# A change to a kernel

A Trainium2 kernel in raw Bass. Each change is traced through the code before it is run; then its result is given, and at the end why.

## The inputs

From the reference program:

~~~python
kernel_name = 'mk_audio_tower_d2_tok_audfeat768_r4_f1310f'
~~~

The reference program's inputs, by name, type and shape:

~~~text
x: float32 [16, 512, 192]
L0_tok_w_qkv: float32 [576, 192]
L0_tok_b_qkv: float32 [576]
L0_tok_w_proj: float32 [192, 192]
L0_tok_b_proj: float32 [192]
L0_attn_qkv_w: float32 [576, 192]
L0_attn_qkv_b: float32 [576]
L0_attn_qkv_B: float32 [576, 192]
L0_attn_proj_w: float32 [192, 192]
L0_attn_proj_b: float32 [192]
L0_attn_proj_B: float32 [192, 192]
L0_ffn_ln1_g: float32 [192]
L0_ffn_ln1_b: float32 [192]
L0_ffn_qkv_w: float32 [192, 576]
L0_ffn_proj_w: float32 [192, 192]
L0_ffn_proj_b: float32 [192]
L0_ffn_ln2_g: float32 [192]
L0_ffn_ln2_b: float32 [192]
L0_ffn_gate_w: float32 [192, 8]
L0_ffn_gate_b: float32 [8]
L0_ffn_w1: float32 [8, 192, 768]
L0_ffn_b1: float32 [8, 768]
L0_ffn_w2: float32 [8, 768, 192]
L0_ffn_b2: float32 [8, 192]
L1_attn_w_qkv: float32 [576, 192]
L1_attn_w_proj: float32 [192, 192]
L1_attn_b_proj: float32 [192]
L1_ffn_w1: float32 [768, 192]
L1_ffn_b1: float32 [768]
L1_ffn_w2: float32 [192, 768]
L1_ffn_b2: float32 [192]
~~~

## The kernel

This version passes the check below. Parts that the changes do not touch are left out, as marked.

~~~python
from contextlib import ExitStack
import numpy as np
import concourse.bass as bass
from concourse import mybir
from concourse.alu_op_type import AluOpType as ALU
ACT = mybir.ActivationFunctionType
F32 = mybir.dt.float32
BF16 = mybir.dt.bfloat16
I32 = mybir.dt.int32
U32 = mybir.dt.uint32
X = mybir.AxisListType.X
P = 128
B = 16
N_IN = 512
C = 192
HEADS = 12
HD = C // HEADS
STRIDE = 4
# ... lines 19 to 21 left out
GROUPS = 3
# ... lines 23 to 26 left out
TG = 512
# ... lines 28 to 30 left out
OT_REG = 0.1
SINKHORN_ITERS = 10
DIAG_VAL = 1000.0
Q_EPS = 1e-8
# ... lines 35 to 58 left out
OFFSET = {}
# ... lines 60 to 64 left out
def build(nc, x, packed, w1, w2, out):
    with ExitStack() as ctx:
# ... lines 67 to 69 left out
        def shared(name):
            part, _, stage = name.partition("_")
# ... lines 72 to 76 left out
        def after(name, n):
            return sem(name), n + B * shared(name)[1]
        def sem(name):
            name = shared(name)[0]
            if name not in sems:
                sems[name] = ctx.enter_context(nc.semaphore(name))
            return sems[name]
        ps = [ctx.enter_context(nc.psum_tensor(f"ps{s}", [P, 4, 512], F32)) for s in range(STREAMS)]
        consts = sb("consts", [P, PACKED])
        def const(name):
            at, rows, cols = OFFSET[name]
# ... lines 88 to 91 left out
        identb = sb("identb", [P, P], BF16)
        diag_off = sb("diag_off", [P, GROUPS, P], BF16)
        diag_one = sb("diag_one", [P, P])
# ... lines 95 to 118 left out
        neg_reg = sb("neg_reg", [P, 1])
# ... lines 120 to 127 left out
        bufs = []
# ... lines 129 to 178 left out
        def dve_stats(dve, part, s, n, keep):
            b = bufs[s]
            nc.vector.bn_stats(b.stats[:, 0:6], b.t1).then_inc(sem(f"{part}_stats"), 1)
            nc.vector.tensor_copy(keep, b.t1).then_inc(sem(f"{part}_kept"), 1)
            dve.wait_ge(*after(f"{part}_stats", n))
            nc.vector.tensor_scalar(allstats[:, bass.ds(n - 1, 1), :].rearrange("p o c -> p (o c)"),
                                    b.stats[:, 0:6], 1.0, None, ALU.mult).then_inc(sem(f"{part}_mv"), 1)
        def rsqrt_steps(y, v, t):
            yield lambda: nc.vector.tensor_scalar(y.bitcast(I32), v.bitcast(I32), -0.5, 1597463007.0,
                                                  ALU.mult, ALU.add)
            for _ in range(3):
                yield lambda: nc.vector.tensor_tensor(t, y, y, ALU.mult)
                yield lambda: nc.vector.scalar_tensor_tensor(out=t, in0=t, scalar=-0.5, in1=v, op0=ALU.mult,
                                                             op1=ALU.mult)
                yield lambda: nc.vector.scalar_tensor_tensor(out=y, in0=t, scalar=1.5, in1=y, op0=ALU.add,
                                                             op1=ALU.mult)
        def dve_normalize(dve, pre, s, n, src, dst):
            nc.vector.tensor_scalar(dst, src, meanvar[:, bass.ds(n - 1, 1), 0:1].rearrange("p o c -> p (o c)"),
                                    rstd[:, bass.ds(n - 1, 1)], ALU.subtract, ALU.mult).then_inc(
                                        sem(f"{pre}_xn"), 1)
        def pe_turn(pe, wait, done, s, n, src, bank):
            pe.wait_ge(*after(wait, n))
            for c in range(2):
                last = nc.tensor.transpose(ps[s][0:HC, bank, c * P:(c + 1) * P],
                                           src[:, c * HC:(c + 1) * HC], ident[:, :])
            last.then_inc(sem(done), 1)
        def act_turned(act, wait, done, s, n, dst, bank, gain=None, bias=None):
            act.wait_ge(*after(wait, n))
            if gain is None:
                nc.scalar.activation(dst, ps[s][0:HC, bank, 0:2 * P].rearrange("p (c n) -> p c n", c=2),
                                     ACT.Copy).then_inc(sem(done), 1)
                return
            for c in range(2):
                last = nc.scalar.activation(dst[:, c, :], ps[s][0:HC, bank, c * P:(c + 1) * P], ACT.Identity,
                                            bias=bias[:, c:c + 1], scale=gain[:, c:c + 1])
            last.then_inc(sem(done), 1)
        def at_pe_qkv(pe, pre, s, n, w):
            pe.wait_ge(*after(f"{pre}_xT", n))
            xT = bufs[s].xT
            for c in range(2):
                nc.tensor.matmul(ps[s][:, 0, 0:2 * C], xT[:, c, 0:P], w[:, c, 0:2 * C],
                                 start=(c == 0), stop=(c == 1))
            for c in range(2):
                last = nc.tensor.matmul(ps[s][:, 1, 0:C], xT[:, c, 0:P], w[:, c, 2 * C:3 * C],
                                        start=(c == 0), stop=(c == 1))
            last.then_inc(sem(f"{pre}_qkv"), 1)
        def dve_split_v(dve, pre, s, n):
            b = bufs[s]
            nc.vector.tensor_copy(b.v_hi, b.v_ext[:, 0:HEADS, :]).then_inc(sem(f"{pre}_vhi"), 1)
            dve.wait_ge(*after(f"{pre}_vhi", n))
            nc.vector.tensor_tensor(b.v_lo, b.v_ext[:, 0:HEADS, :], b.v_hi, ALU.subtract)
        def at_dve_qkv(dve, pre, s, n, bias):
            b = bufs[s]
            dve.wait_ge(*after(f"{pre}_qkv", n))
            qk = ps[s][:, 0, 0:2 * C].rearrange("p (h d) -> p h d", d=HD)
            v = ps[s][:, 1, 0:C].rearrange("p (h d) -> p h d", d=HD)
            if bias is None:
                nc.vector.tensor_copy(b.qk_pad[:, 0:2 * HEADS, 0:HD], qk)
                last = nc.vector.tensor_copy(b.v_ext[:, 0:HEADS, 0:HD], v)
            else:
                bv = bias.rearrange("p (h d) -> p h d", d=HD)
                nc.vector.tensor_tensor(b.qk_pad[:, 0:2 * HEADS, 0:HD], qk, bv[:, 0:2 * HEADS, :], ALU.add)
                last = nc.vector.tensor_tensor(b.v_ext[:, 0:HEADS, 0:HD], v, bv[:, 2 * HEADS:, :], ALU.add)
# ... lines 242 to 244 left out
        def at_pe_turn_qk(pe, pre, s, n):
            pe.wait_ge(*after(f"{pre}_pad", n))
            b = bufs[s]
            for g in range(2 * GROUPS):
# ... lines 249 to 251 left out
        def at_act_qk(act, pre, s, n):
            b = bufs[s]
            act.wait_ge(*after(f"{pre}_qkturned", n))
            flat = ps[s][:, 0:2, :].rearrange("p b n -> p (b n)")
            nc.scalar.activation(b.kT[:, :, 0, :], flat[:, GROUPS * P:2 * GROUPS * P].rearrange(
                "p (g n) -> p g n", g=GROUPS), ACT.Copy)
            nc.scalar.activation(b.qT, flat[:, 0:GROUPS * P].rearrange("p (g n) -> p g n", g=GROUPS),
# ... lines 259 to 264 stand in the diff
        def score_view(s):
            return ps[s][:, :, 0:GROUPS * P].rearrange("p j (g k) -> p j g k", g=GROUPS)
        def at_pe_scores(pe, pre, s, n):
            b = bufs[s]
            pe.wait_ge(*after(f"{pre}_qkT", n))
            for h in HEAD_ORDER:
                g, r = h // 4, 32 * (h % 4)
                last = nc.tensor.matmul(ps[s][:, h % 4, g * P:(g + 1) * P], b.qT[r:r + HD, g, :],
                                        b.kT[r:r + HD, g, 0, :], start=True, stop=True)
            last.then_inc(sem(f"{pre}_scores"), 1)
        def dve_softmax_shift(dve, wait, pre, s, n, sc, a, g, keys):
            b = bufs[s]
            dve.wait_ge(*after(wait, n))
            for k in range(a):
                last = nc.vector.tensor_reduce(b.mx[:, k * g:(k + 1) * g], sc[:, k], X, ALU.max)
# ... lines 280 to 282 left out
            for k in range(a):
                last = nc.vector.tensor_tensor(p4[:, k], sc[:, k],
                                               b.mx[:, k * g:(k + 1) * g].unsqueeze(2).to_broadcast([P, g, keys]),
                                               ALU.subtract)
            last.then_inc(sem(f"{pre}_shifted"), 1)
        def act_exp(act, pre, s, n):
            act.wait_ge(*after(f"{pre}_shifted", n))
            nc.scalar.activation(bufs[s].p, bufs[s].p, ACT.Exp, scale=SCALE).then_inc(sem(f"{pre}_probs"), 1)
# ... lines 291 to 296 left out
        def act_probs(act, pre, s, n):
            act.wait_ge(*after(f"{pre}_pturned", n))
            nc.scalar.activation(bufs[s].pT[:, 0:8 * P],
                                 ps[s][:, 0:2, :].rearrange("p b n -> p (b n)"),
                                 ACT.Copy).then_inc(sem(f"{pre}_pT_a"), 1)
        def dve_probs(dve, pre, s, n):
            dve.wait_ge(*after(f"{pre}_pturned", n))
            nc.vector.tensor_copy(bufs[s].pT[:, 8 * P:12 * P], ps[s][:, 2, :]).then_inc(sem(f"{pre}_pT_b"), 1)
# ... lines 305 to 308 left out
        def at_dve_probs(dve, pre, s, n):
            dve.wait_ge(*after(f"{pre}_pT_hi", n))
            nc.vector.tensor_tensor(bufs[s].pT_lo, ps[s][:, 0:3, :].rearrange("p b n -> p (b n)"),
                                    bufs[s].pT_hi, ALU.subtract).then_inc(sem(f"{pre}_pT_lo"), 1)
# ... lines 313 to 323 left out
        def dve_softmax_norm(dve, pre, s, n, at=0):
# ... lines 325 to 327 left out
            nc.vector.reciprocal(b.rec[:, :], o[:, :, HD]).then_inc(sem(f"{pre}_rec"), 1)
# ... lines 329 to 332 left out
        def pe_project(pe, pre, s, n, w):
            pe.wait_ge(*after(f"{pre}_onT", n))
            for c in range(2):
                last = nc.tensor.matmul(ps[s][:, 1, 0:C], bufs[s].onT[:, c, :], w[:, c, :],
                                        start=(c == 0), stop=(c == 1))
            last.then_inc(sem(f"{pre}_proj"), 1)
# ... lines 339 to 354 left out
        def _(sp):
            sp.dma_start(consts[:, :], packed[:, :]).then_inc(sem("consts_loaded"), 16)
            for s in range(STREAMS):
                sp.dma_start(bufs[s].xT, x[s]).then_inc(sem(f"tok_x{s}"), 16)
# ... lines 359 to 398 left out
        def _(pool):
            nc.gpsimd.memset(ident[:, :], 0.0).then_inc(sem("mask_zero"), 1)
            nc.gpsimd.memset(identb[:, :], 0.0).then_inc(sem("mask_zero"), 1)
            nc.gpsimd.memset(diag_off[:, :, :], 0.0).then_inc(sem("mask_zero"), 1)
            nc.gpsimd.memset(diag_one[:, :], 0.0).then_inc(sem("mask_zero"), 1)
# ... lines 404 to 436 left out
        def _(pe):
# ... lines 438 to 442 left out
            def tok_qk(s, n, dma):
                pe.wait_ge(sem(f"tok_x{s}"), dma)
                xT = bufs[s].xT
                for part in range(2):
                    o = tiles(s, 2 * part, STRIDE)
                    for t in range(STRIDE):
                        for c in range(2):
                            cols = slice(t, N_IN, STRIDE) if part == 0 else slice(t * P, (t + 1) * P)
# ... lines 451 to 453 left out
                    last.then_inc(sem(f"tok_{'qk'[part]}"), 1)
# ... lines 455 to 473 left out
            def tok_scores(s, n, half):
# ... lines 475 to 489 left out
                last.then_inc(sem(f"tok{half}_scores"), 1)
            def tok_pv(s, n, half):
                b = bufs[s]
                pe.wait_ge(*after(f"tok{half}_pT_a", n))
                pe.wait_ge(*after(f"tok{half}_pT_b", n))
                pT = b.pT.rearrange("p (l h n) -> p l h n", l=6, h=2)
# ... lines 496 to 504 left out
                last.then_inc(sem(f"tok{half}_pv" if half == 0 else "tok_pv"), 1)
            with pe.Fori(0, B - STREAMS + 1, STREAMS) as i:
# ... lines 507 to 515 left out
                both(lambda s, n: pe_project(pe, "tok", s, n, tok_pw), i + 1)
                pe.wait_ge(sem("tok_h"), i + STREAMS)
            for pre, w, pw in (("at", chunks("at_w"), chunks("at_pw")), ("ff", chunks("ff_w"), chunks("ff_pw"))):
                with pe.Fori(0, B - STREAMS + 1, STREAMS) as i:
                    both(lambda s, n: pe_turn(pe, f"{pre}_xn", f"{pre}_xturned", s, n, bufs[s].xn, 0), i + 1)
# ... lines 521 to 525 left out
                    both(lambda s, n: pe_turn(pe, f"{pre}_on", f"{pre}_oturned", s, n, bufs[s].on, 0), i + 1)
                    both(lambda s, n: pe_project(pe, pre, s, n, pw), i + 1)
            with pe.Fori(0, B - STREAMS + 1, STREAMS) as i:
                both(lambda s, n: pe_turn(pe, "ff2_xn", "ff2_xturned", s, n, bufs[s].xn, 0), i + 1)
                def gate(s, n):
                    pe.wait_ge(*after("ff2_xT", n))
                    for c in range(2):
                        last = nc.tensor.matmul(ps[s][:, 1, 0:EXPERTS], bufs[s].xT[:, c, 0:P],
# ... lines 534 to 537 left out
            with pe.Fori(0, B - STREAMS + 1, STREAMS) as i:
# ... lines 539 to 542 left out
                def bias2(s, n):
                    pe.wait_ge(*after("moe_cwT", n))
                    nc.tensor.matmul(ps[s][:, 1, 0:C], bufs[s].onT[0:EXPERTS, 0, :], const("b2"),
# ... lines 546 to 549 left out
            with pe.Fori(0, EXPERTS - 1, 2) as e:
                for k in range(2):
                    pe.wait_ge(sem(f"moe_w1_{k}"), e * 8 + 16)
                    pe.wait_ge(sem(f"moe_w2_{k}"), e * 8 + 16)
                    for g in range(NG):
                        moe_up(pe, e, k, g)
                        if g > 0:
# ... lines 557 to 588 stand in the diff
                if it == 0:
                    pe.wait_ge(*after("l1_kernel_lo", n))
                else:
                    pe.wait_ge(sem("l1_xlo"), halfs(n, it - 1))
                for k in range(HEADS):
                    for part in (b.hi, b.lo):
                        last = nc.tensor.matmul(ps[s][:, 3, SUMS + 2 * k:SUMS + 2 * k + 2],
                                                part[:, k * P:(k + 1) * P], b.x_parts[:, k, :],
                                                start=(part is b.hi), stop=(part is b.lo))
                last.then_inc(sem("l1_sums"), 1)
            def l1_turn_u(s, n):
# ... lines 600 to 608 stand in the diff
            def l1_turn_max(s, n):
                pe.wait_ge(*after("l1_rowmax", n))
                nc.tensor.transpose(ps[s][0:HEADS, 3, 0:P], bufs[s].stats12, ident[:, :]).then_inc(
                    sem("l1_maxturned"), 1)
            def l1_spread_max(s, n):
# ... lines 614 to 660 stand in the diff
            p0 = ps[0]
            pe.wait_ge(sem("q_wmax"), 1)
            for c in range(2):
                last = nc.tensor.transpose(p0[0:HC, 3, c * P:(c + 1) * P], wmax[:, c * HC:(c + 1) * HC], ident[:, :])
            last.then_inc(sem("q_wmaxturned"), 1)
# ... lines 666 to 678 left out
            for c in range(2):
                for m in range(HT):
                    nc.tensor.transpose(tb[0:HC, c, m * P:(m + 1) * P], w1_q[:, m, c * HC:(c + 1) * HC],
                                        identb[:, :])
            for c in range(2):
                for m in range(HT):
                    last = nc.tensor.transpose(tb[:, 2 + m // 3, (m % 3) * C + c * HC:(m % 3) * C + (c + 1) * HC],
                                               w2_q[:, c, m * P:(m + 1) * P], identb[0:HC, 0:HC])
# ... lines 687 to 726 left out
        def _(act):
# ... lines 728 to 739 left out
            for pre in ("at", "ff"):
                with act.Fori(0, B - STREAMS + 1, STREAMS) as i:
                    gain, bias = (const("ln1_g"), const("ln1_b")) if pre == "ff" else (None, None)
                    both(lambda s, n: act_turned(act, f"{pre}_xturned", f"{pre}_xT", s, n,
                                                 bufs[s].xT[:, :, 0:P], 0, gain, bias), i + 1)
# ... lines 745 to 747 left out
                    both(lambda s, n: act_turned(act, f"{pre}_oturned", f"{pre}_onT", s, n, bufs[s].onT, 0), i + 1)
            with act.Fori(0, B - STREAMS + 1, STREAMS) as i:
                both(lambda s, n: act_turned(act, "ff2_xturned", "ff2_xT", s, n, bufs[s].xT[:, :, 0:P], 0,
                                             const("ln2_g"), const("ln2_b")), i + 1)
                def keep(s, n):
                    act.wait_ge(*after("ff2_xT", n))
                    for c in range(2):
                        last = nc.scalar.activation(featT[:, c, bass.ds((i + s) * P, P)],
                                                    bufs[s].xT[:, c, 0:P], ACT.Copy)
# ... lines 757 to 760 left out
            nc.scalar.activation(gw[:, :, 1:2], gw[:, :, 3:4], ACT.Exp).then_inc(sem("moe_gapexp"), 1)
            with act.Fori(0, B - STREAMS + 1, STREAMS) as i:
                def cwT(s, n):
                    act.wait_ge(*after("moe_cwturned", n))
                    nc.scalar.activation(bufs[s].onT[0:EXPERTS, 0, :], ps[s][0:EXPERTS, 0, 0:P],
# ... lines 766 to 768 left out
            with act.Fori(0, EXPERTS - 1, 2) as e:
                for k in range(2):
# ... lines 771 to 773 left out
                    for g in range(NG):
                        act.wait_ge(sem("moe_out"), e * B + k * B + g * 4 + 4)
                        for m in range(HT):
                            act.wait_ge(sem("moe_hidden"), e * (NG * HT) + k * NG * HT + g * HT + m + 1)
                            nc.scalar.activation(he[g % 2][:, m, :], ps[0][:, (g * HT + m) % 4, :], ACT.Gelu,
                                                 bias=b1cur[:, k, m:m + 1]).then_inc(
# ... lines 780 to 795 stand in the diff
                                     ACT.Copy).then_inc(sem("l1_uT"), 1)
            def probs(s, n):
                act.wait_ge(*after("l1_z", n))
                nc.scalar.activation(bufs[s].hi, bufs[s].pT, ACT.Exp).then_inc(sem("l1_probs_hi"), 1)
                act.wait_ge(*after("l1_probs_hi", n))
                nc.scalar.activation(bufs[s].pT, bufs[s].pT, ACT.Exp).then_inc(sem("l1_probs"), 1)
# ... lines 802 to 815 stand in the diff
                    act.wait_ge(*after("q_xturned", n))
                    for c in range(2):
                        last = nc.scalar.activation(featT[:, c, bass.ds((i + s) * P, P)],
                                                    ps[s][0:HC, 0, c * P:(c + 1) * P], ACT.Copy)
# ... lines 820 to 822 left out
            for g in range(NG):
                for m in range(HT):
                    k = g * HT + m
                    act.wait_ge(sem("q_up"), k + 1)
                    nc.scalar.activation(gelu_out[:, m, g * TG:(g + 1) * TG], ps[k % 8 // 4][:, k % 4, :],
                                         ACT.Gelu, bias=const("q_b1")[:, m:m + 1],
                                         scale=small[:, 48 + m:49 + m]).then_inc(sem("q_gelu"), 1)
        @block.vector
        def _(dve):
            for s in range(STREAMS):
                nc.vector.memset(bufs[s].qk_pad, 0.0).then_inc(sem("pads_ready"), 1)
                nc.vector.memset(bufs[s].v_ext, 1.0).then_inc(sem("pads_ready"), 1)
            nc.vector.memset(neg_reg[:, :], -1.0 / OT_REG).then_inc(sem("pads_ready"), 1)
# ... lines 836 to 843 left out
            def residual(pre, s, n, h, bias):
                dve.wait_ge(*after(f"{pre}_proj", n))
                nc.vector.tensor_tensor(bufs[s].t1, ps[s][:, 1, 0:C], bias, ALU.add).then_inc(sem(f"{pre}_biased"), 1)
                dve.wait_ge(*after(f"{pre}_biased", n))
                nc.vector.tensor_tensor(bufs[s].t1, h, bufs[s].t1, ALU.add).then_inc(sem(f"{pre}_h"), 1)
            tok_b = const("tok_b")
            def tok_pool(s, n):
                dve.wait_ge(*after("tok_q", n))
                q4 = ps[s][:, 0:2, :].rearrange("p b n -> p (b n)").rearrange("p (t n) -> p n t", t=STRIDE)
                nc.vector.tensor_reduce(bufs[s].xn, q4[:, 0:C, :], X, ALU.max).then_inc(sem("tok_pooled"), 1)
# ... lines 854 to 875 left out
            def tok_qT(s, n):
                dve.wait_ge(*after("tok_turned", n))
                nc.vector.tensor_copy(bufs[s].qT, ps[s][:, 3, 0:GROUPS * P].rearrange(
                    "p (g n) -> p g n", g=GROUPS)).then_inc(sem("tok_qT"), 1)
            with dve.Fori(0, B - STREAMS + 1, STREAMS) as i:
# ... lines 881 to 890 left out
                def tok_out(s, n):
                    dve.wait_ge(*after("tok_proj", n))
                    nc.vector.tensor_tensor(bufs[s].t1, ps[s][:, 1, 0:C], const("tok_pb"), ALU.add).then_inc(sem("tok_h"), 1)
# ... lines 894 to 896 left out
            def rstd_all(part):
                dve.wait_ge(*after(f"{part}_mv", B))
# ... lines 899 to 917 left out
            with dve.Fori(0, B - STREAMS + 1, STREAMS) as i:
                def own_residual(s, n):
                    nc.vector.tensor_scalar(bufs[s].t1, row(n),
                                            meanvar[:, bass.ds(n - 1, 1), 0:1].rearrange("p o c -> p (o c)"),
                                            rstd[:, bass.ds(n - 1, 1)], ALU.subtract, ALU.mult).then_inc(
# ... lines 923 to 927 left out
            with dve.Fori(0, B - STREAMS + 1, STREAMS) as i:
# ... lines 929 to 933 left out
                def ff_out(s, n):
# ... lines 935 to 937 left out
                    nc.vector.tensor_tensor(row(n), row(n), bufs[s].t1, ALU.add).then_inc(sem("ff_sum"), 1)
                both(ff_out, i + 1)
            rstd_all("n3")
            with dve.Fori(0, B - STREAMS + 1, STREAMS) as i:
                both(lambda s, n: dve_normalize(dve, "ff2", s, n, row(n, x3), bufs[s].xn), i + 1)
                def take_logits(s, n):
                    dve.wait_ge(*after("ff_logits", n))
                    nc.vector.tensor_tensor(logits[:, bass.ds(i + s, 1), :].rearrange("p o c -> p (o c)"),
                                            ps[s][:, 1, 0:EXPERTS], const("gate_b"), ALU.add).then_inc(
# ... lines 947 to 965 left out
            link(nc.vector.tensor_tensor(logits[:, :, :], ia, gidx[:, :, 1:2].to_broadcast([P, B, EXPERTS]),
                                         ALU.is_equal))
            link(nc.vector.tensor_tensor(cw[:, :, :], cw[:, :, :], gw[:, :, 2:3].to_broadcast([P, B, EXPERTS]),
                                         ALU.mult))
            link(nc.vector.tensor_tensor(logits[:, :, :], logits[:, :, :],
                                         gw[:, :, 1:2].to_broadcast([P, B, EXPERTS]), ALU.mult))
            nc.vector.tensor_tensor(cw[:, :, :], cw[:, :, :], logits[:, :, :], ALU.add).then_inc(sem("moe_cw"), 1)
            dve.wait_ge(sem("moe_cw"), 1)
            with dve.Fori(0, B - STREAMS + 1, STREAMS) as i:
# ... lines 975 to 979 left out
                def add_bias2(s, n):
                    dve.wait_ge(*after("moe_bias2", n))
                    nc.vector.tensor_tensor(row(n), row(n), ps[s][:, 1, 0:C], ALU.add).then_inc(
# ... lines 983 to 989 left out
            with dve.Fori(0, EXPERTS - 1, 2) as e:
                for k in range(2):
                    nc.vector.tensor_copy(cwcur[:, k, :].unsqueeze(2), cw[:, :, bass.ds(e + k, 1)]).then_inc(
                        sem("moe_cwcur"), 1)
                    dve.wait_ge(sem("moe_cwcur"), e + k + 1)
                    for t in range(B):
                        dve.wait_ge(sem("moe_out"), e * B + k * B + t + 1 + 8)
                        nc.vector.scalar_tensor_tensor(
                            out=hs[:, t, :], in0=ps[1][:, t % 4, 0:C], scalar=cwcur[:, k, t:t + 1],
                            in1=hs[:, t, :], op0=ALU.mult, op1=ALU.add).then_inc(sem("moe_added"), 1)
            dve.wait_ge(sem("moe_added"), EXPERTS * B + 4)
            nc.vector.memset(bufs[0].qk_pad, 0.0)
            nc.vector.memset(bufs[0].v_ext[:, 0:HEADS, :], 1.0)
            for t in range(B):
                nc.vector.bn_stats(allstats[:, t, :], hs[:, t, :]).then_inc(sem("n4_mv"), 1)
            rstd_all("n4")
# ... lines 1006 to 1014 stand in the diff
                                        ALU.add).then_inc(sem("l1_norm2"), 1)
# ... lines 1016 to 1048 stand in the diff
                dve.wait_ge(sem("l1_sums"), half_steps(n, it))
                nc.vector.tensor_reduce(b.n2, ps[s][:, 3, SUMS:SUMS + 2 * HEADS].rearrange(
                    "p (h k) -> p h k", k=2), X, ALU.add).then_inc(sem("l1_summed"), 1)
                dve.wait_ge(sem("l1_summed"), half_steps(n, it))
                if it < 2 * SINKHORN_ITERS - 1:
                    with nc.allow_low_precision(reason="the second part holds what this one leaves"):
                        nc.vector.reciprocal(b.x_parts[:, :, 0], b.n2)
                nc.vector.reciprocal(x, b.n2).then_inc(sem("l1_scaled"), 1)
                dve.wait_ge(sem("l1_scaled"), half_steps(n, it))
                if it < 2 * SINKHORN_ITERS - 1:
                    nc.vector.tensor_tensor(b.x_parts[:, :, 1], x, b.x_parts[:, :, 0],
                                            ALU.subtract).then_inc(sem("l1_xlo"), 1)
            def split_u(s, n):
                b = bufs[s]
                nc.vector.tensor_copy(b.u_parts[:, 0:HEADS], b.rec).then_inc(sem("l1_u0"), 1)
                dve.wait_ge(*after("l1_u0", n))
                nc.vector.tensor_tensor(b.nt, b.rec, b.u_parts[:, 0:HEADS], ALU.subtract).then_inc(
                    sem("l1_ur"), 1)
                dve.wait_ge(*after("l1_ur", n))
                nc.vector.tensor_copy(b.u_parts[:, HEADS:2 * HEADS], b.nt).then_inc(sem("l1_u1"), 1)
# ... lines 1069 to 1084 stand in the diff
                nc.vector.tensor_reduce(b.stats[0:HEADS, 0:1], ps[s][0:HEADS, 3, 0:P], X,
                                        ALU.max).then_inc(sem("l1_headmax"), 1)
                dve.wait_ge(*after("l1_headmax", n))
                nc.vector.reciprocal(b.stats[0:HEADS, 1:2], b.stats[0:HEADS, 0:1]).then_inc(
                    sem("l1_headrec"), 1)
# ... lines 1090 to 1108 stand in the diff
                dve_stats(dve, "n5", s, n, row(n))
            def l1_stage(post, half, pre):
                for it in range(2 * SINKHORN_ITERS):
                    if half:
                        rescale(*half, it)
# ... lines 1114 to 1145 stand in the diff
                both(lambda s, n: dve_normalize(dve, "q", s, n, row(n), bufs[s].xn), i + 1)
                dve.wait_ge(sem("q_featT"), i + STREAMS)
            dve.wait_ge(sem("q_featT"), B)
            A96 = slice(0, HC)
            hi2, lo2, abs2 = small[A96, 0:2], small[A96, 2:4], small[A96, 4:6]
# ... lines 1151 to 1154 left out
            def absmax(dst, src):
                return nc.vector.tensor_reduce(dst, src, X, ALU.max, apply_absolute_value=True)
            nc.vector.tensor_reduce(wmax, w1n.rearrange("p m n -> p n m"), X, ALU.max,
                                    apply_absolute_value=True).then_inc(sem("q_wmax"), 1)
            nc.vector.tensor_reduce(hi2, featT[:, :, :], X, ALU.max)
            link(nc.vector.tensor_reduce(lo2, featT[:, :, :], X, ALU.min))
# ... lines 1161 to 1163 left out
            link(nc.vector.tensor_reduce(wm2, ps[0][A96, 3, 0:2 * P].rearrange("p (c n) -> p c n", c=2), X, ALU.max))
            link(nc.vector.reciprocal(wm2, wm2))
            link(nc.vector.tensor_tensor(wm2, abs2, wm2, ALU.mult))
            for step in rsqrt_steps(abs2, wm2, pw2):
                link(step())
# ... lines 1169 to 1172 left out
            link(nc.vector.tensor_scalar(up2, up2, 1.0, None, ALU.add))
# ... lines 1174 to 1177 left out
            link(nc.vector.reciprocal(rc2, cs2))
# ... lines 1179 to 1183 left out
            def quant_range(pre, rows, at):
# ... lines 1185 to 1191 left out
                sc, lo, hi, rs = (small[:, at + k:at + k + 1] for k in (4, 5, 6, 10))
# ... lines 1193 to 1238 left out
            nc.vector.tensor_reduce(small[:, 30:31], small[:, 64:64 + NG], X, ALU.max).then_inc(sem("q_hmax"), 1)
            dve.wait_ge(sem("q_hmaxturned"), 1)
            nc.vector.tensor_reduce(small[0:1, 31:32], ps[0][0:1, 0, 0:P], X, ALU.max).then_inc(sem("q_hmaxone"), 1)
# ... lines 1242 to 1247 left out
            for g in range(NG):
                part = gelu_out[:, :, g * TG:(g + 1) * TG]
                link(nc.vector.tensor_scalar(part, part, rsh, ROUND, ALU.mult, ALU.add))
                nc.vector.tensor_scalar(hqs[g], part, ROUND, 127.0, ALU.subtract, ALU.min).then_inc(sem("q_hq"), 1)
# ... lines 1252 to 1265 left out
            nc.vector.tensor_tensor(hs[:, :, :], hs[:, :, :], oq, ALU.add).then_inc(sem("result"), 1)
# ... lines 1267 to 1291 left out
    for name, (at, n, cols) in OFFSET.items():
# ... lines 1293 to 1304 left out
~~~

## The check

Each version is built for the chip and then run in the instruction-level simulator with its race detector on. The run must end, and the outputs must be finite and agree with the reference within bounds. A version can fail by a data race, a semaphore race, a deadlock, NaN or inf, wrong values, a read of memory that it has not written, or a refusal by the build. The simulator fills memory that was never written with NaN and refuses most reads of bytes that still belong to an earlier tile.

## Change 1, to the kernel above

~~~diff
--- before.py
+++ after.py
@@ -259,6 +259,7 @@
                                  ACT.Copy).then_inc(sem(f"{pre}_qkT"), 1)
         HEAD_ORDER = [g * 4 + j for g in range(GROUPS) for j in range(4)]
         SUMS = 400
+        BANK_ORDER = (0, 2, 3, 1)
         TOK_PV = 300
         def place(h):
             return (h % 4) * GROUPS + h // 4
@@ -557,32 +558,30 @@
                             moe_down(pe, e, k, g - 1)
                     moe_down(pe, e, k, NG - 1)
             l1_w, l1_pw = chunks("l1_w"), chunks("l1_pw")
-            def l1_qv(s, n):
-                pe.wait_ge(*after("l1_xT", n))
-                for part in range(2):
-                    for c in range(2):
-                        last = nc.tensor.matmul(ps[s][:, 2, part * C:(part + 1) * C], bufs[s].xT[:, c, 0:P],
-                                                l1_w[:, c, 2 * part * C:(2 * part + 1) * C],
-                                                start=(c == 0), stop=(c == 1))
-                last.then_inc(sem("l1_qv"), 1)
+            def l1_qv(s, n, part, c):
+                if part == 0 and c == 0:
+                    pe.wait_ge(*after("l1_xT", n))
+                last = nc.tensor.matmul(ps[s][:, 2 - part, part * C:(part + 1) * C], bufs[s].xT[:, c, 0:P],
+                                        l1_w[:, c, 2 * part * C:(2 * part + 1) * C],
+                                        start=(c == 0), stop=(c == 1))
+                if c == 1:
+                    last.then_inc(sem("l1_" + "qv"[part]), 1)
             def l1_turn_q(s, n):
                 pe.wait_ge(*after("l1_pad", n))
                 for g in range(GROUPS):
-                    last = nc.tensor.transpose(ps[s][:, 3, g * P:(g + 1) * P],
+                    last = nc.tensor.transpose(ps[s][:, 0, g * P:(g + 1) * P],
                                                bufs[s].qk_pad[:, 4 * g:4 * g + 4, :], ident[:, :])
                 last.then_inc(sem("l1_qturned"), 1)
-            def l1_gram(s, n, j):
-                b = bufs[s]
-                if j == 0:
-                    pe.wait_ge(*after("l1_qT", n))
-                nc.tensor.matmul(ps[s][:, j, 0:GROUPS * P], identb[:, :],
-                                 diag_off[:, :, :].rearrange("p a n -> p (a n)"),
-                                 start=True, stop=False, skip_group_check=True)
-                for g in range(GROUPS):
-                    last = nc.tensor.matmul(ps[s][:, j, g * P:(g + 1) * P], b.qT[32 * j:32 * j + HD, g, :],
-                                            b.qT[32 * j:32 * j + HD, g, :], start=False, stop=True,
-                                            skip_group_check=True)
-                if j == 3:
+            def l1_gram(s, n, j, g):
+                b = bufs[s]
+                if g == 0:
+                    nc.tensor.matmul(ps[s][:, j, 0:GROUPS * P], identb[:, :],
+                                     diag_off[:, :, :].rearrange("p a n -> p (a n)"),
+                                     start=True, stop=False, skip_group_check=True)
+                last = nc.tensor.matmul(ps[s][:, j, g * P:(g + 1) * P], b.qT[32 * j:32 * j + HD, g, :],
+                                        b.qT[32 * j:32 * j + HD, g, :], start=False, stop=True,
+                                        skip_group_check=True)
+                if g == GROUPS - 1:
                     last.then_inc(sem("l1_gram"), 1)
             def l1_half_step(s, n, it):
                 b = bufs[s]
@@ -600,9 +599,10 @@
                 pe.wait_ge(*after("l1_uparts", n))
                 nc.tensor.transpose(ps[s][:, 3, 0:P // 2].bitcast(BF16), bufs[s].u_parts,
                                     identb[:, :]).then_inc(sem("l1_uturned"), 1)
-            def l1_u_rows(s, n):
-                pe.wait_ge(*after("l1_uT", n))
-                for h in range(HEADS):
+            def l1_u_rows(s, n, half):
+                if half == 0:
+                    pe.wait_ge(*after("l1_uT", n))
+                for h in range(8 * half, 8 + 4 * half):
                     last = nc.tensor.matmul(ps[s][:, h // 4, (h % 4) * P:(h % 4 + 1) * P],
                                             pick[:, h, :], bufs[s].uT_parts, start=True, stop=True)
                 last.then_inc(sem("l1_urows"), 1)
@@ -614,47 +614,83 @@
                 pe.wait_ge(*after("l1_maxdiag", n))
                 nc.tensor.matmul(ps[s][:, 3, P:P + HEADS], ones[0:HEADS, :], bufs[s].maxdiag,
                                  start=True, stop=True).then_inc(sem("l1_maxspread"), 1)
-            def l1_pv(s, n):
-                b = bufs[s]
-                pe.wait_ge(*after("l1_probs_lo", n))
+            def l1_pv_diagonal(s, n):
+                pe.wait_ge(*after("l1_sv", n))
+                nc.tensor.matmul(ps[s][:, 3, 0:HEADS * (HD + 1)], diag_one[:, :], bufs[s].v_ext[:, 0:HEADS, :],
+                                 start=True, stop=False, skip_group_check=True)
+            def l1_pv(s, n, half):
+                b = bufs[s]
                 o = ps[s][:, 3, 0:HEADS * (HD + 1)]
-                nc.tensor.matmul(o, diag_one[:, :], b.v_ext[:, 0:HEADS, :], start=True, stop=False,
-                                 skip_group_check=True)
-                for h in range(HEADS):
+                if half == 0:
+                    pe.wait_ge(*after("l1_probs_lo", n))
+                for h in range(HEADS // 2 * half, HEADS // 2 * (half + 1)):
                     for part in (b.hi, b.lo):
                         for v in (b.v_hi, b.v_lo):
                             last = nc.tensor.matmul(o[:, h * (HD + 1):(h + 1) * (HD + 1)],
                                                     part[:, place(h) * P:(place(h) + 1) * P], v[:, h, :],
                                                     start=False, stop=True, skip_group_check=True)
-                last.then_inc(sem("l1_pv"), 1)
+                if half == 1:
+                    last.then_inc(sem("l1_pv"), 1)
+            def l1_project(s, n, c):
+                if c == 0:
+                    pe.wait_ge(*after("l1_onT", n))
+                last = nc.tensor.matmul(ps[s][:, 1, 0:C], bufs[s].onT[:, c, :], l1_pw[:, c, :],
+                                        start=(c == 0), stop=(c == 1))
+                if c == 1:
+                    last.then_inc(sem("l1_proj"), 1)
             def l1_stage(post, half, pre):
                 for it in range(2 * SINKHORN_ITERS):
                     if half:
                         l1_half_step(*half, it)
+                    if pre and it == 14:
+                        pe.wait_ge(*after("l1_vcopy", pre[1]))
                     if post:
                         if it == 1:
                             l1_turn_u(*post)
-                        if it == 2:
-                            l1_u_rows(*post)
+                        if it in (2, 3):
+                            l1_u_rows(*post, it - 2)
+                        if it == 6:
+                            l1_turn_max(*post)
+                        if it == 7:
+                            l1_spread_max(*post)
+                        if it == 9:
+                            l1_pv_diagonal(*post)
+                        if it in (11, 12):
+                            l1_pv(*post, it - 11)
+                        if it == 13:
+                            pe_turn(pe, "l1_on", "l1_oturned", *post, bufs[post[0]].on, 3)
+                        if it in (14, 15):
+                            l1_project(*post, it - 14)
+                    if pre:
                         if it == 4:
-                            l1_turn_max(*post)
-                        if it == 5:
-                            l1_spread_max(*post)
-                        if it == 8:
-                            l1_pv(*post)
-                        if it == 9:
-                            pe_turn(pe, "l1_on", "l1_oturned", *post, bufs[post[0]].on, 0)
-                        if it == 10:
-                            pe_project(pe, "l1", *post, l1_pw)
-                    if pre:
-                        if it == 5:
                             pe_turn(pe, "l1_xn", "l1_xturned", *pre, bufs[pre[0]].xn, 2)
-                        if it == 6:
-                            l1_qv(*pre)
-                        if it == 12:
+                        if it in (5, 6):
+                            l1_qv(*pre, 0, it - 5)
+                        if it in (8, 10):
+                            l1_qv(*pre, 1, (it - 8) // 2)
+                        if it == 13:
                             l1_turn_q(*pre)
-                        if it in (13, 14, 15, 16):
-                            l1_gram(*pre, it - 13)
+                        if it == 14:
+                            pe.wait_ge(*after("l1_qT", pre[1]))
+                            l1_gram(*pre, 0, 0)
+                            l1_gram(*pre, 0, 1)
+                        if it == 15:
+                            l1_gram(*pre, 0, 2)
+                            l1_gram(*pre, 2, 0)
+                        if it == 16:
+                            l1_gram(*pre, 2, 1)
+                            l1_gram(*pre, 2, 2)
+                        if it == 17:
+                            l1_gram(*pre, 3, 0)
+                            l1_gram(*pre, 3, 1)
+                        if it == 18:
+                            l1_gram(*pre, 3, 2)
+                            if post:
+                                pe.wait_ge(*after("l1_biased", post[1]))
+                            l1_gram(*pre, 1, 0)
+                        if it == 19:
+                            l1_gram(*pre, 1, 1)
+                            l1_gram(*pre, 1, 2)
             sinkhorn_stages(pe, l1_stage)
             with pe.Fori(0, B - STREAMS + 1, STREAMS) as i:
                 both(lambda s, n: pe_turn(pe, "q_xn", "q_xturned", s, n, bufs[s].xn, 0), i + 1)
@@ -780,16 +816,17 @@
                                                      sem("moe_gelu"), 1)
             def qT(s, n):
                 act.wait_ge(*after("l1_qturned", n))
-                nc.scalar.activation(bufs[s].qT, ps[s][:, 3, 0:GROUPS * P].rearrange(
+                nc.scalar.activation(bufs[s].qT, ps[s][:, 0, 0:GROUPS * P].rearrange(
                     "p (g n) -> p g n", g=GROUPS), ACT.Copy).then_inc(sem("l1_qT"), 1)
-            def kernel_exp(s, n):
-                act.wait_ge(*after("l1_gram", n))
-                nc.scalar.activation(bufs[s].hi.rearrange("p (j n) -> p j n", j=4),
-                                     ps[s][:, :, 0:GROUPS * P], ACT.Exp,
-                                     scale=1.0 / OT_REG, bias=neg_reg[:, 0:1])
-                nc.scalar.activation(bufs[s].p.rearrange("p (j n) -> p j n", j=4),
-                                     ps[s][:, :, 0:GROUPS * P], ACT.Exp,
-                                     scale=1.0 / OT_REG, bias=neg_reg[:, 0:1]).then_inc(sem("l1_kernel"), 1)
+            def kernel_exp(s, n, k):
+                b = bufs[s]
+                j = BANK_ORDER[k]
+                act.wait_ge(sem("l1_gram"), n * 4 + (k + 1 - 4))
+                for dst in (b.hi, b.p):
+                    last = nc.scalar.activation(dst[:, j * GROUPS * P:(j + 1) * GROUPS * P],
+                                                ps[s][:, j, 0:GROUPS * P], ACT.Exp,
+                                                scale=1.0 / OT_REG, bias=neg_reg[:, 0:1])
+                last.then_inc(sem("l1_kernel"), 1)
             def uT(s, n):
                 act.wait_ge(*after("l1_uturned", n))
                 nc.scalar.activation(bufs[s].uT_parts, ps[s][0:3 * HEADS, 3, 0:P // 2].bitcast(BF16),
@@ -802,14 +839,15 @@
             def l1_stage(post, half, pre):
                 if post:
                     uT(*post)
-                    probs(*post)
                 if pre:
                     act_turned(act, "l1_xturned", "l1_xT", *pre, bufs[pre[0]].xT[:, :, 0:P], 2)
                 if post:
-                    act_turned(act, "l1_oturned", "l1_onT", *post, bufs[post[0]].onT, 0)
+                    probs(*post)
+                    act_turned(act, "l1_oturned", "l1_onT", *post, bufs[post[0]].onT, 3)
                 if pre:
                     qT(*pre)
-                    kernel_exp(*pre)
+                    for k in range(4):
+                        kernel_exp(*pre, k)
             sinkhorn_stages(act, l1_stage)
             with act.Fori(0, B - STREAMS + 1, STREAMS) as i:
                 def keep(s, n):
@@ -1006,9 +1044,9 @@
             def q_squares(s, n):
                 b = bufs[s]
                 q, q2 = b.p[:, 0:C], b.p[:, C:2 * C]
-                dve.wait_ge(*after("l1_qv", n))
-                nc.vector.tensor_copy(q, ps[s][:, 2, 0:C]).then_inc(sem("l1_q"), 1)
                 dve.wait_ge(*after("l1_q", n))
+                nc.vector.tensor_copy(q, ps[s][:, 2, 0:C]).then_inc(sem("l1_qcopy"), 1)
+                dve.wait_ge(*after("l1_qcopy", n))
                 nc.vector.tensor_tensor(q2, q, q, ALU.mult).then_inc(sem("l1_squares"), 1)
                 dve.wait_ge(*after("l1_squares", n))
                 nc.vector.tensor_reduce(b.n2, q2.rearrange("p (h d) -> p h d", d=HD), X,
@@ -1016,33 +1054,39 @@
                 dve.wait_ge(*after("l1_norm2", n))
             def q_newton(s, n, lo, hi):
                 b = bufs[s]
-                for k, step in enumerate(rsqrt_steps(b.sv, b.n2, b.nt)):
+                for k, step in enumerate(rsqrt_steps(b.stats12, b.n2, b.nt)):
                     if lo <= k < hi:
                         step().then_inc(sem("l1_newton"), 1)
                         dve.wait_ge(sem("l1_newton"), n * 10 + (k + 1 - 10))
-            def q_lengths(s, n):
-                b = bufs[s]
-                nc.vector.tensor_tensor(b.sv, b.sv, b.n2, ALU.mult).then_inc(sem("l1_root"), 1)
+            def q_unit(s, n):
+                b = bufs[s]
+                length = b.stats12
+                nc.vector.tensor_tensor(length, length, b.n2, ALU.mult).then_inc(sem("l1_root"), 1)
                 dve.wait_ge(*after("l1_root", n))
-                nc.vector.tensor_scalar(b.sv, b.sv, Q_EPS, None, ALU.add).then_inc(sem("l1_norm"), 1)
+                nc.vector.tensor_scalar(length, length, Q_EPS, None, ALU.add).then_inc(sem("l1_norm"), 1)
                 dve.wait_ge(*after("l1_norm", n))
-                nc.vector.reciprocal(b.sv, b.sv).then_inc(sem("l1_rnorm"), 1)
-            def q_unit(s, n):
-                b = bufs[s]
+                nc.vector.reciprocal(length, length).then_inc(sem("l1_rnorm"), 1)
                 dve.wait_ge(*after("l1_rnorm", n))
                 nc.vector.tensor_tensor(b.qk_pad[:, 0:HEADS, 0:HD], b.p[:, 0:C].rearrange("p (h d) -> p h d", d=HD),
-                                        b.sv.unsqueeze(2).to_broadcast([P, HEADS, HD]), ALU.mult)
+                                        length.unsqueeze(2).to_broadcast([P, HEADS, HD]),
+                                        ALU.mult).then_inc(sem("l1_pad"), 1)
                 nc.vector.memset(b.x_parts[:, :, 0:1], 1.0)
                 nc.vector.memset(b.x_parts[:, :, 1:2], 0.0)
-                nc.vector.tensor_copy(b.v_ext[:, 0:HEADS, 0:HD],
-                                      ps[s][:, 2, C:2 * C].rearrange("p (h d) -> p h d", d=HD)).then_inc(
-                                          sem("l1_pad"), 1)
-                dve.wait_ge(*after("l1_pad", n))
+            def take_v(s, n):
+                dve.wait_ge(*after("l1_v", n))
+                nc.vector.tensor_copy(bufs[s].v_ext[:, 0:HEADS, 0:HD],
+                                      ps[s][:, 1, C:2 * C].rearrange("p (h d) -> p h d", d=HD)).then_inc(
+                                          sem("l1_vcopy"), 1)
+                dve.wait_ge(*after("l1_vcopy", n))
                 dve_split_v(dve, "l1", s, n)
-            def kernel_lo(s, n):
-                b = bufs[s]
-                dve.wait_ge(*after("l1_kernel", n))
-                nc.vector.tensor_tensor(b.lo, b.p, b.hi, ALU.subtract).then_inc(sem("l1_kernel_lo"), 1)
+            def kernel_lo(s, n, k):
+                b = bufs[s]
+                cols = slice(BANK_ORDER[k] * GROUPS * P, (BANK_ORDER[k] + 1) * GROUPS * P)
+                dve.wait_ge(sem("l1_kernel"), n * 4 + (k + 1 - 4))
+                last = nc.vector.tensor_tensor(b.lo[:, cols], b.p[:, cols], b.hi[:, cols], ALU.subtract)
+                if k == 3:
+                    last.then_inc(sem("l1_kernel_lo"), 1)
+            HALF = HEADS // 2 * P
             def rescale(s, n, it):
                 b = bufs[s]
                 x = b.rec if it % 2 == 0 else b.mx
@@ -1069,16 +1113,22 @@
                 dve.wait_ge(*after("l1_u1", n))
                 nc.vector.tensor_tensor(b.u_parts[:, 2 * HEADS:3 * HEADS], b.nt, b.u_parts[:, HEADS:2 * HEADS],
                                         ALU.subtract).then_inc(sem("l1_uparts"), 1)
-            def transport(s, n):
-                b = bufs[s]
-                dve.wait_ge(*after("l1_urows", n))
-                nc.vector.tensor_tensor(b.pT, b.p, ps[s][:, 0:3, :].rearrange("p b n -> p (b n)"),
+            def transport(s, n, half):
+                b = bufs[s]
+                cols = slice(8 * P * half, (8 + 4 * half) * P)
+                dve.wait_ge(*after("l1_urows", 2 * n + (half - 1)))
+                nc.vector.tensor_tensor(b.pT[:, cols], b.p[:, cols],
+                                        ps[s][:, 0:3, :].rearrange("p b n -> p (b n)")[:, cols],
                                         ALU.mult).then_inc(sem("l1_ku"), 1)
-                dve.wait_ge(*after("l1_ku", n))
-                nc.vector.tensor_reduce(b.stats12, b.pT.rearrange("p (h n) -> p h n", h=HEADS), X,
-                                        ALU.max).then_inc(sem("l1_kumax"), 1)
-                dve.wait_ge(*after("l1_kumax", n))
-                nc.vector.tensor_tensor(b.stats12, b.stats12, b.mx, ALU.mult).then_inc(sem("l1_rowmax"), 1)
+            def row_max(s, n, half):
+                b = bufs[s]
+                dve.wait_ge(*after("l1_ku", 2 * n + (half - 1)))
+                nc.vector.tensor_reduce(b.stats12[:, 6 * half:6 * half + 6],
+                                        b.pT[:, half * HALF:(half + 1) * HALF].rearrange("p (h n) -> p h n", n=P),
+                                        X, ALU.max).then_inc(sem("l1_kumax"), 1)
+                if half == 1:
+                    dve.wait_ge(*after("l1_kumax", 2 * n))
+                    nc.vector.tensor_tensor(b.stats12, b.stats12, b.mx, ALU.mult).then_inc(sem("l1_rowmax"), 1)
             def head_max(s, n):
                 b = bufs[s]
                 dve.wait_ge(*after("l1_maxturned", n))
@@ -1090,19 +1140,26 @@
                 dve.wait_ge(*after("l1_headrec", n))
                 nc.vector.tensor_scalar(b.maxdiag, ident[0:HEADS, 0:HEADS], b.stats[0:HEADS, 1:2], SCALE,
                                         ALU.mult, ALU.mult).then_inc(sem("l1_maxdiag"), 1)
-            def scaled_z(s, n):
-                b = bufs[s]
+            def z_rows(s, n):
                 dve.wait_ge(*after("l1_maxspread", n))
-                nc.vector.tensor_tensor(b.sv, b.mx, ps[s][:, 3, P:P + HEADS], ALU.mult).then_inc(
+                nc.vector.tensor_tensor(bufs[s].sv, bufs[s].mx, ps[s][:, 3, P:P + HEADS], ALU.mult).then_inc(
                     sem("l1_sv"), 1)
                 dve.wait_ge(*after("l1_sv", n))
-                pT3 = b.pT.rearrange("p (h n) -> p h n", h=HEADS)
-                nc.vector.tensor_tensor(pT3, pT3, b.sv.unsqueeze(2).to_broadcast([P, HEADS, P]),
-                                        ALU.mult).then_inc(sem("l1_z"), 1)
-            def probs_lo(s, n):
-                b = bufs[s]
-                dve.wait_ge(*after("l1_probs", n))
-                nc.vector.tensor_tensor(b.lo, b.pT, b.hi, ALU.subtract).then_inc(sem("l1_probs_lo"), 1)
+            def scaled_z(s, n, half):
+                b = bufs[s]
+                z = b.pT[:, half * HALF:(half + 1) * HALF].rearrange("p (h n) -> p h n", n=P)
+                last = nc.vector.tensor_tensor(
+                    z, z, b.sv[:, 6 * half:6 * half + 6].unsqueeze(2).to_broadcast([P, 6, P]), ALU.mult)
+                if half == 1:
+                    last.then_inc(sem("l1_z"), 1)
+            def probs_lo(s, n, half):
+                b = bufs[s]
+                cols = slice(half * HALF, (half + 1) * HALF)
+                if half == 0:
+                    dve.wait_ge(*after("l1_probs", n))
+                last = nc.vector.tensor_tensor(b.lo[:, cols], b.pT[:, cols], b.hi[:, cols], ALU.subtract)
+                if half == 1:
+                    last.then_inc(sem("l1_probs_lo"), 1)
             def l1_out(s, n):
                 residual("l1", s, n, row(n), const("l1_pb"))
                 dve.wait_ge(*after("l1_h", n))
@@ -1114,32 +1171,44 @@
                     if post:
                         if it == 0:
                             split_u(*post)
-                        if it == 2:
-                            transport(*post)
-                        if it == 4:
+                        if it in (2, 3):
+                            transport(*post, it - 2)
+                        if it in (4, 5):
+                            row_max(*post, it - 4)
+                        if it == 6:
                             head_max(*post)
-                        if it == 5:
-                            scaled_z(*post)
                         if it == 7:
-                            probs_lo(*post)
-                        if it == 8:
+                            z_rows(*post)
+                        if it in (7, 8):
+                            scaled_z(*post, it - 7)
+                        if it in (10, 11):
+                            probs_lo(*post, it - 10)
+                        if it == 12:
                             dve_softmax_norm(dve, "l1", *post)
-                        if it == 10:
+                        if it == 15:
                             l1_out(*post)
                     if pre:
                         if it == 3:
                             dve_normalize(dve, "l1", *pre, row(pre[1]), bufs[pre[0]].xn)
                         if it == 6:
                             q_squares(*pre)
-                        if it in (7, 8, 9):
-                            q_newton(*pre, 3 * it - 21, 3 * it - 18)
-                        if it == 10:
-                            q_newton(*pre, 9, 10)
-                            q_lengths(*pre)
-                        if it == 11:
+                        if it in (7, 8):
+                            q_newton(*pre, it - 7, it - 6)
+                        if it == 9:
+                            q_newton(*pre, 2, 6)
+                        if it in (10, 11):
+                            q_newton(*pre, 2 * it - 14, 2 * it - 12)
+                        if it == 12:
                             q_unit(*pre)
+                        if it == 13:
+                            take_v(*pre)
+                        if it == 17:
+                            kernel_lo(*pre, 0)
                         if it == 18:
-                            kernel_lo(*pre)
+                            kernel_lo(*pre, 1)
+                        if it == 19:
+                            kernel_lo(*pre, 2)
+                            kernel_lo(*pre, 3)
             sinkhorn_stages(dve, l1_stage)
             rstd_all("n5")
             with dve.Fori(0, B - STREAMS + 1, STREAMS) as i:
~~~

### Trace

1. Hunks in order.
- `BANK_ORDER = (0, 2, 3, 1)` is new.
- PE: `l1_qv` is split by part and c. q goes to bank 2 cols 0:192, v to bank 1 cols 192:384, with semaphores `l1_q` and `l1_v`. `l1_turn_q` moves to bank 0. `l1_gram` is split by (j, g) and gives 4 increments per tile. `l1_u_rows` is split into heads 0–7 and 8–11, with 2 increments. The diagonal matmul leaves `l1_pv`, which is halved. `l1_project` replaces `pe_project`. The `l1_on` turn moves to bank 3, and the schedule is new.
- ACT: `qT` reads bank 0, `kernel_exp` goes bank by bank, `probs` follows the x turn, and the o turn reads bank 3.
- DVE: `l1_qcopy` and `l1_vcopy` are new, Newton runs in `b.stats12` instead of `b.sv`, and `take_v` is new. `kernel_lo`, `transport`, `row_max`, `scaled_z` and `probs_lo` are pieced. The schedule is new.

2. `sinkhorn_stages` is left out. The signature `(post, half, pre)` with shared `bufs[s]` and `ps[s]` is consistent with post and pre on one stream and half on the other. The worst case is taken: post and pre share all four banks and every buffer.

3. Counts.
- Gram: for n=1 the waits `n * 4 + (k + 1 - 4)` are 1, 2, 3, 4; for n=16 they are 61 to 64. PE increments at g==2, finishing bank 0 at it 15, bank 2 at it 16, bank 3 at it 18 and bank 1 at it 19. That is BANK_ORDER. `l1_kernel` counts alike.
- `l1_urows`: `2 * n + (half - 1)` gives 1, 2 at n=1 and 31, 32 at n=16, against two increments per tile. `l1_ku` and `l1_kumax` match.
- Newton: ranges 0–1, 1–2, 2–6, 6–8 and 8–10 cover steps 0 to 9 once.
- Heads: `range(8 * half, 8 + 4 * half)` is 0–7, then 8–11, so banks 0,1 then 2.
- `shared` is partly left out; the arithmetic here takes these l1-only names without an offset.

4. Bank 2. `transport(1)` reads it on DVE at it 3. Can the x turn overwrite it at PE it 4? `pe_turn` waits `l1_xn`, which `dve_normalize` gives after that read on the strict-FIFO DVE queue. PE then writes q only after `l1_xT`, so ACT's read is over. `q_squares` reads q at it 6. The gram of bank 2 starts at it 15, after `l1_turn_q` waited `l1_pad`, itself downstream of that copy.

5. Bank 1. v is written at its 8 and 10, after `transport(0)` (it 2), which precedes the `l1_xn` already awaited. The projection's start=True would collide with DVE's v read, but `pe.wait_ge(*after("l1_vcopy", pre[1]))` stands before `l1_project` at it 14. The residual then reads bank 1, and gram bank 1 at it 18 waits `l1_biased`. Without a post, the vcopy wait alone covers the bank.

6. Bank 3. The u turn is read by ACT, then `l1_u_rows` waits `l1_uT`. The max turn and spread are chained through `l1_headmax`, `l1_headrec` and `l1_maxdiag`. The diagonal at it 9 waits `l1_sv`, the multiply that reads the spread. From it 9 to it 12 nothing else writes this stream's bank 3, so the accumulation bits set by its start=True hold; the Trainium skill states that such a start clears the whole 2 KiB bank. The o turn waits `l1_on`, formed from that output. ACT reads the turn, PE waits `l1_onT` at it 14, and gram bank 3 begins at it 17.

7. Bank 0. `l1_turn_q` at it 13 follows the transport read. Gram bank 0 waits `l1_qT` at it 14, past ACT's read. Each bank's gram is spread over iterations, but no foreign start falls into an open bank: the projection at its 14–15 is in bank 1, and the grams of those iterations are in banks 0 and 2.

8. Does Newton in `stats12` overwrite post's row maxima? PE reads them in `l1_turn_max` at it 6. DVE's `head_max` waits `l1_maxturned` in that iteration, and the first Newton step comes at it 7. `b.sv` then belongs to post alone. Each Newton step waits for its predecessor, and `q_unit` waits root, norm and rnorm.

9. v buffers. `take_v` at it 13 overwrites `v_ext`, `v_hi` and `v_lo`. The diagonal's read at PE it 9 precedes `l1_v` at it 10. `l1_pv` reads `v_hi` and `v_lo` at its 11–12, later than `l1_v`, so that semaphore does not cover them. DVE's `dve_softmax_norm` at it 12 consumes the result; its opening wait is left out, but its reciprocal of `o` needs the finished sums, so it is the covering point.

10. `x_parts` memsets now follow the `l1_pad` increment. Does PE read early? Half step 0 waits `l1_kernel_lo`, given by DVE at it 19, behind the memsets and other semaphored DVE work. Unsignalled `kernel_lo` pieces 0–2 precede the signalled piece on the same queue.

11. hi, lo, p. `kernel_exp` writes `hi` after gram bank 0, behind all of `l1_pv` on PE, where the Trainium skill says matmuls complete in program order. `p` holds q until `q_unit`; `l1_pad`, `l1_qturned`, `l1_qT` and `l1_gram` chain that read before the write. `probs` waits the single `l1_z`, given only after both halves. `probs_lo` half 1 follows half 0's wait. Columns j*384 match `place(h)`.

12. Deadlock. ACT's order uT (PE it 1), x turn (4), probs (DVE 8), o turn (13), qT (13), exp (15, 16, 18, 19) follows production. DVE it 6 needs `l1_q` from PE it 6. DVE it 12 needs pv from PE it 12, whose half step 12 needs only DVE it 11. PE it 14 needs `take_v` from DVE it 13. PE it 18 needs `l1_biased` from DVE it 15, which needs the projection of PE it 15. DVE its 17, 18 and 19 need grams of PE its 15, 16, and 18 with 19. No backward edge closes a cycle.

13. Legality. Operands keep their engines, and each DVE instruction has at most one PSUM input. Net new semaphores are two (`l1_v`, `l1_qcopy`, `l1_vcopy` in, `l1_qv` out); the total cannot be formed. `stats12` takes `bitcast` and `unsqueeze` as `sv` did; its declaration is left out.

14. Weighing: no fault follows from the printed lines. The riskiest new access is the projection and gram into bank 1 around v, closed by the `l1_vcopy` and `l1_biased` waits. What remains open is the unseen semaphore total, buffer declarations and stage driver. A pass is expected.

Verdict before the run: it passes the check (chance of passing: 83 in 100).

### Result

The version passed the check.

## Why change 1 passed

A near version failed with a data race:

~~~text
PsumBankConflict: PSUM bank conflict (core 0): PE WRITE(ps0) and the earlier Activation READ(ps0) both use PSUM bank 0, partitions 0-31, and nothing orders them: the earlier instruction is Activation instruction #610 and engine PE is only synchronized with Activation instructions through #609.
Prior Instruction I-4749 : ACT Activation wait:S[oturned]>=R[Activation_tmp_4746] out=[dt.float32@arena_set+9328:[[19968, 96], [1, 256]]] in=[dt.float32@ps0_set:[[2048, 96], [1, 256]], 0, 1, 0] func=ActivationFunctionType.Copy  update:S[onT]++1
[cut]
~~~

From that version to this one:

~~~diff
--- before.py
+++ after.py
@@ -616,4 +616,5 @@
                                  start=True, stop=True).then_inc(sem("l1_maxspread"), 1)
             def l1_pv_diagonal(s, n):
+                pe.wait_ge(*after("l1_sv", n))
                 nc.tensor.matmul(ps[s][:, 3, 0:HEADS * (HD + 1)], diag_one[:, :], bufs[s].v_ext[:, 0:HEADS, :],
                                  start=True, stop=False, skip_group_check=True)
@@ -843,5 +844,5 @@
                 if post:
                     probs(*post)
-                    act_turned(act, "l1_oturned", "l1_onT", *post, bufs[post[0]].onT, 0)
+                    act_turned(act, "l1_oturned", "l1_onT", *post, bufs[post[0]].onT, 3)
                 if pre:
                     qT(*pre)
~~~

The easiest break is PSUM bank 0 near iteration 13. PE issues `pe_turn(pe, "l1_on", "l1_oturned", *post, bufs[post[0]].on, 3)` and then `l1_turn_q`, which writes bank 0 after waiting only for `l1_pad`. That wait says nothing about ACT's copy of the turned output; PE learns of the copy from `l1_onT`, which it first awaits in `l1_project` at iteration 14.

The line that keeps this right is `act_turned(act, "l1_oturned", "l1_onT", *post, bufs[post[0]].onT, 3)`. ACT reads the bank that PE filled, and gram starts that bank only at iteration 17, after the `l1_onT` wait.

The near version had `0` there. Its message shows an ACT Copy that waits on `oturned`, reads 96 partitions by 256 columns of `ps0` at offset 0, updates `onT`, and meets a PE write in bank 0. PE was synchronized only through #609, and the read was #610. The PE write is not named; the transposes of `l1_turn_q` are likely. That read would also have taken its data from a bank the turn never wrote (effect not run).

The rule, stated by the message and by the Trainium skill's PSUM page, is that two engines on one bank and quadrant need an order.

On a chip. No chip run of this version is shown, and a pass in the simulator leaves that open.

The trace in hindsight. The forecast was right. Step 6 decided it: the turn and ACT's read are in bank 3, PE waits `l1_onT` at iteration 14, and gram takes the bank at 17. Step 7 orders the users of bank 0 that it names correctly but does not say that an o turn read there would be unordered with `l1_turn_q`. Recounted: gram waits 1 to 4 and 61 to 64, `l1_urows` 31 and 32 at n=16, Newton steps 0 to 9, semaphores three in and one out. Steps 2, 3, 9 and 13 rest on left-out lines: the stage driver, `shared`, the opening of `dve_softmax_norm`, and buffer declarations. The result settles those doubts for the build and the simulator: the semaphores fit, and no stage pairing raced or hung.

To carry over. When a rescheduled kernel moves a transpose to another PSUM bank, check that the writer and the reader on the other engine name the same bank. Then check that the next writer of that bank is ordered after the reader, by a wait for the reader's own increment or for a later one chained behind it.
